# A change to a kernel

A Trainium2 kernel in Tile for eight cores. Each change is traced through the code before it is run; then its result is given, and at the end why.

## The inputs

From the reference program:

~~~python
kernel_name = 'mk_conv_preact_d1_conv_nhwc64_9be2af'
_drawn_inputs = setup_float32
def setup_float32(seed: int = 0):
    np.random.seed(seed)
    _w = jnp.asarray
    def _rec_inputs():
        import jax
        import jax.numpy as jnp
        _gk = jax.random.key(0)
        x = -0.0001246 + 0.9999 * jax.random.normal(jax.random.fold_in(_gk, 1), (8192, 9, 9, 64), jnp.float32)
        return x
    x = _rec_inputs()
    def _L0_conv_setup():
        import jax, jax.numpy as jnp
        import numpy as np
        WS, STRIDE, GRID, HW = (3, 2, 4, 9)
        HEADS, HEAD_DIM, DIM = (4, 16, 64)
        INNER = HEADS * HEAD_DIM
        BATCH = 8192
        _RI = (np.arange(GRID) * STRIDE)[:, None] + np.arange(WS)[None, :]
        _coords = np.array([[x, y] for x in range(WS) for y in range(WS)])
        _REL = _coords[None, :, :] - _coords[:, None, :] + (WS - 1)
        key = jax.random.key(0)
        ks = jax.random.split(key, 6)
        return {'x': jax.random.normal(ks[0], (BATCH, HW, HW, DIM), jnp.float32), 'w_qkv': jax.random.normal(ks[1], (3 * INNER, DIM), jnp.float32) * 0.05, 'pos_embedding': jax.random.normal(ks[2], (2 * WS - 1, 2 * WS - 1), jnp.float32), 'w1': jax.random.normal(ks[3], (DIM // 2, INNER), jnp.float32) * 0.05, 'b1': jnp.zeros((DIM // 2,), jnp.float32), 'ln_g': jnp.ones((DIM // 2,), jnp.float32), 'ln_b': jnp.zeros((DIM // 2,), jnp.float32), 'w2': jax.random.normal(ks[4], (DIM, DIM // 2), jnp.float32) * 0.05, 'b2': jnp.zeros((DIM,), jnp.float32)}
    _L0_conv_all = _L0_conv_setup()
    _L0_conv_in = {k: v for k, v in _L0_conv_all.items() if k in ('w_qkv', 'pos_embedding', 'w1', 'b1', 'ln_g', 'ln_b', 'w2', 'b2', )}
    del _L0_conv_all
    return {
        "x": x,
        "L0_conv_w_qkv": _L0_conv_in["w_qkv"],
        "L0_conv_pos_embedding": _L0_conv_in["pos_embedding"],
        "L0_conv_w1": _L0_conv_in["w1"],
        "L0_conv_b1": _L0_conv_in["b1"],
        "L0_conv_ln_g": _L0_conv_in["ln_g"],
        "L0_conv_ln_b": _L0_conv_in["ln_b"],
        "L0_conv_w2": _L0_conv_in["w2"],
        "L0_conv_b2": _L0_conv_in["b2"],
    }
def setup_float32(seed=0):
    import zlib
    import numpy as np
    out = dict(_drawn_inputs(seed))
    spreads = {'L0_conv_b1': (0.0, 0.1),
     'L0_conv_ln_g': (1.0, 0.2),
     'L0_conv_ln_b': (0.0, 0.442),
     'L0_conv_b2': (0.0, 0.1)}
    factors = {}
    for name, (base, spread) in spreads.items():
        noise = np.random.default_rng([zlib.crc32(name.encode()), seed]).standard_normal(out[name].shape)
        drawn = base * np.exp(spread * noise) if base else spread * noise
        out[name] = jnp.asarray(drawn.astype(out[name].dtype))
    for name, factor in factors.items():
        out[name] = (out[name] * factor).astype(out[name].dtype)
    return out
def setup_inputs():
    return {k: jnp.asarray(v).astype(jnp.bfloat16) for k, v in setup_float32(0).items()}
~~~

## The kernel

This version passes the check below.

~~~python
import numpy as np
import concourse.bass as bass
from concourse import mybir
from concourse.libnrt import PhysicalAddress
from concourse.replica_groups import get_dma_mask_from_physical, logical_to_physical_core_id
BF = mybir.dt.bfloat16
F32 = mybir.dt.float32
ACT = mybir.ActivationFunctionType
ALU = mybir.AluOpType
AX = mybir.AxisListType
NCORE = 8
T = 128
ROOT = (2, 3) + (4,) * 5
PEER = (2, 3) + (4,) * 7
BLK = 32
LOG_MAX = 27.5
SUM_MAX = 2.0 ** 62
def input_shard_spec():
    return {}
def _consts():
    c = {}
    a = np.arange(128)
    for nb in (2, 3, 4):
        c[f"perm{nb}"] = np.eye(128, dtype=np.float32)[:, :32 * nb]
        c[f"perm{nb}"][:32 * nb] = np.eye(32 * nb)[(16 * nb * (a // 16 % 2) + 16 * (a // 32) + a % 16)[:32 * nb]]
    c["ident"] = np.eye(128, dtype=np.float32)
    p = np.arange(128)
    sec, ch = p // 64, p % 64
    same = (ch[:, None] // 2 == ch[None, :] // 2).astype(np.float32)
    c["gsum0"] = same * (sec[:, None] == 0)
    c["gsum1"] = same
    blk = (p[:, None] // 32 == p[None, :] // 32).astype(np.float32)
    c["mean32"] = blk / 32.0
    c["cent32"] = np.eye(128, dtype=np.float32) - blk / 32.0
    z = np.zeros((108, 16, 64), np.float32)
    for m in range(16):
        for h in range(4):
            z[27 * h:27 * h + 27, m, 16 * h + m] = 1.0
    c["zden"] = z.reshape(108, 1024)
    oh = np.zeros((25, 36, 27), np.float32)
    mk = np.zeros((27, 36), np.float32)
    for gx in range(4):
        for r in range(3):
            for s in range(3):
                col = gx * 9 + r * 3 + s
                for rj in range(3):
                    for sj in range(3):
                        j = rj * 9 + 2 * gx + sj
                        oh[(rj - r + 2) * 5 + (sj - s + 2), col, j] = 1.0
                        mk[j, col] = 1.0
    c["oneh"] = oh.reshape(25, 972)
    c["wmask"] = mk
    c["wneg"] = np.tile((mk - 1.0) * np.float32(1e30), (4, 1)).astype(np.float32)
    return c
def _widen(nc, acc, v):
    nc.vector.tensor_tensor(out=acc, in0=v, in1=acc, op=ALU.max)
    nc.vector.scalar_tensor_tensor(out=acc, in0=v, scalar=-1.0, in1=acc, op0=ALU.mult, op1=ALU.max)
class K:
    pass
def _setup(tc, nc, ins, k, pool, spool, pp, dpool):
    cn = _consts()
    scr = k.px.tile([128, 5184], BF, name="scr", tag="x")
    used = [0]
    def scratch(p, n):
        used[0] += n
        return scr[0:p, used[0] - n:used[0]]
    def const(name, temp=False):
        a = cn[name]
        d = nc.inline_tensor(a, name="cst_" + name)
        t = scratch(*a.shape) if temp else pool.tile(list(a.shape), BF, name="c_" + name)[:]
        nc.gpsimd.dma_start(out=t, in_=d[:, :])
        return t
    k.ident = const("ident")
    k.perm = {nb: const(f"perm{nb}") for nb in (2, 3, 4)}
    k.gsum0 = const("gsum0")
    k.gsum1 = const("gsum1")
    k.mean32 = const("mean32")
    cent = const("cent32", True)
    k.zden = const("zden")
    oneh = const("oneh", True)
    wmask = const("wmask", True)
    wq, w1, w2 = ins["L0_conv_w_qkv"], ins["L0_conv_w1"], ins["L0_conv_w2"]
    wqs = pool.tile([64, 3, 64], BF, name="wqs")
    nc.sync.dma_start(out=wqs[:], in_=wq[:, :].rearrange("(t o) c -> o t c", t=3))
    k.wbd = []
    for t in range(3):
        pt = pp.tile([128, 2, 1024], BF, name="ptw", tag="h")
        nc.tensor.transpose(pt[0:64, 0, 0:64], wqs[:, t, :], k.ident[0:64, 0:64])
        nc.tensor.transpose(pt[64:128, 0, 0:64], wqs[:, t, :], k.ident[0:64, 0:64])
        wb = pool.tile([128, 128], BF, name=f"wbd{t}")
        nc.vector.memset(wb[:], 0.0)
        for z in (0, 64):
            dst, src = wb[z:z + 64, z:z + 64], pt[z:z + 64, 0, 0:64]
            if t < 2:
                dst, src = dst.rearrange("p (d h) -> p h d", h=4), src.rearrange("p (h d) -> p h d", h=4)
            nc.vector.tensor_copy(out=dst, in_=src)
        k.wbd.append(wb)
    w1s = pool.tile([32, 64], BF, name="w1s")
    nc.sync.dma_start(out=w1s[:], in_=w1[:, :])
    pw = pp.tile([128, 2, 512], F32, name="pw1", tag="h")
    nc.tensor.matmul(pw[0:64, 0, 0:32], lhsT=w1s[:], rhs=cent[0:32, 0:32], start=True, stop=True)
    w1r = scratch(64, 288).rearrange("p (r o) -> p r o", o=32)
    nc.vector.tensor_copy(out=w1r, in_=pw[0:64, 0:1, 0:32].to_broadcast([64, 9, 32]))
    dr = dpool.tile([576, 32], BF, name="w1rep")
    nc.sync.dma_start(out=dr[:, :].rearrange("(c r) o -> c r o", r=9), in_=w1r)
    gt = scratch(128, 288).rearrange("p (r o) -> p r o", o=32)
    for hf in range(2):
        nc.sync.dma_start(out=gt[64 * hf:64 * hf + 64], in_=dr[:, :].rearrange("(i p) o -> p i o", p=64))
    k.wrot = pool.tile([128, 17, 32], BF, name="wrot")
    nc.vector.memset(k.wrot[:], 0.0)
    for r in range(9):
        nc.sync.dma_start(out=k.wrot[r:128:9, r:r + 9], in_=gt[r:128:9])
    k.zero = pool.tile([128, 128], BF, name="zero")
    nc.vector.memset(k.zero[:], 0.0)
    k.o2 = pool.tile([128, 17, 256], BF, name="o2")
    nc.vector.memset(k.o2[:].rearrange("p a b -> p (a b)").bitcast(mybir.dt.uint32), 0)
    w2s = pool.tile([64, 32], BF, name="w2s")
    nc.sync.dma_start(out=w2s[:], in_=w2[:, :])
    k.w2bd = pool.tile([128, 256], BF, name="w2bd")
    nc.vector.memset(k.w2bd[:], 0.0)
    pt2 = pp.tile([128, 2, 1024], BF, name="ptw2", tag="h")
    for cl in range(4):
        nc.tensor.transpose(pt2[32 * cl:32 * cl + 32, 0, 0:64], w2s[:], k.ident[0:64, 0:64])
    for cl in range(4):
        nc.vector.tensor_copy(out=k.w2bd[32 * cl:32 * cl + 32, 64 * cl:64 * cl + 64], in_=pt2[32 * cl:32 * cl + 32, 0, 0:64])
    vb = pool.tile([128, 3], BF, name="vb")
    for j, nm in enumerate(("L0_conv_b1", "L0_conv_ln_g", "L0_conv_ln_b")):
        for cl in range(4):
            nc.scalar.dma_start(out=vb[32 * cl:32 * cl + 32, j:j + 1], in_=ins[nm][:].unsqueeze(1))
    pb = pp.tile([128, 2, 512], F32, name="pb", tag="h")
    nc.tensor.matmul(pb[:, 0, 0:1], lhsT=cent, rhs=vb[:, 0:1], start=True, stop=True)
    k.vec = pool.tile([128, 4], F32, name="vec")
    nc.vector.tensor_copy(out=k.vec[:, 0:1], in_=pb[:, 0, 0:1])
    nc.vector.tensor_copy(out=k.vec[:, 1:3], in_=vb[:, 1:3])
    nc.vector.memset(k.vec[:, 3:4], 1e-5)
    k.b1c, k.lng, k.lnb, k.eps = (k.vec[:, j:j + 1] for j in range(4))
    k.b2 = pool.tile([128, 64], BF, name="b2")
    nc.sync.dma_start(out=k.b2[:], in_=ins["L0_conv_b2"][:].unsqueeze(0).to_broadcast([128, 64]))
    pos = pool.tile([25, 1], BF, name="pos")
    nc.sync.dma_start(out=pos[:], in_=ins["L0_conv_pos_embedding"][:, :].rearrange("a b -> (a b)").unsqueeze(1))
    pe = pp.tile([128, 2, 512], F32, name="pe", tag="h")
    for col in range(36):
        nc.tensor.matmul(pe[0:27, 0, col:col + 1], lhsT=oneh[:, 27 * col:27 * col + 27],
                         rhs=pos[:], start=True, stop=True)
    k.biasv = pool.tile([27, 36], F32, name="biasv")
    nc.vector.tensor_copy(out=k.biasv[:], in_=pe[0:27, 0, 0:36])
    ef = pool.tile([27, 36], F32, name="ef")
    nc.scalar.activation(out=ef[:], in_=k.biasv[:], func=ACT.Exp)
    k.expb = pool.tile([108, 36], BF, name="expb")
    eb = pool.tile([27, 36], BF, name="eb")
    nc.vector.tensor_tensor(out=eb[:], in0=ef[:], in1=wmask, op=ALU.mult)
    for h in range(4):
        nc.sync.dma_start(out=k.expb[27 * h:27 * h + 27], in_=eb[:])
    k.lmax = pool.tile([128, 144], F32, name="lmax")
    nc.gpsimd.memset(k.lmax[:], 0.0)
    _widen(nc, k.lmax[0:27, 0:36], k.biasv[:])
    k.flags = pool.tile([1, NCORE * 128], F32, name="flags")
    nc.gpsimd.memset(k.flags[:], 0.0)
    k.flag = pool.tile([128, 1], F32, name="flag")
    k.verdict = pool.tile([1, 1], mybir.dt.int32, name="verdict")
    k.kbd = []
    k.vbd = []
    k.xt = []
    for j in range(2):
        if j == 0:
            kb = pool.tile([128, 216 * 32 + 640], BF, name="kbd")
            nc.gpsimd.memset(kb[:].bitcast(mybir.dt.uint32), 0)
            k.kbd += [kb, kb]
        vb_ = pool.tile([108, 2, 2, 4, 2, 64, 4], BF, name=f"vbd{j}")
        nc.vector.memset(vb_[:].rearrange("p a b c d e f -> p (a b c d e f)").bitcast(mybir.dt.uint32), 0)
        k.vbd.append(vb_)
        x_ = pool.tile([128, 64, T], BF, name=f"xt{j}")
        nc.gpsimd.memset(x_[:, 45:64].rearrange("p a b -> p (a b)").bitcast(mybir.dt.uint32), 0)
        k.xt.append(x_)
    nc.scalar.preload_act_table_set("natural_log_exp_and_others")
    k.blkno = 0
class _Tile:
    def __init__(self, tc, nc, k, t, nblk, xsrc):
        self.tc, self.nc, self.k, self.t, self.xsrc = tc, nc, k, t, xsrc
        self.nblk, self.n = nblk, 32 * nblk
        self.xt = k.xt[t % 2][:].rearrange("p a b -> p (a b)")[:, 0:64 * self.n].rearrange("p (q i) -> p q i", i=self.n)
    def load(self):
        self.x = self.k.px.tile([T, 5184], BF, name="x", tag="x")
        self.nc.sync.dma_start(out=self.x[0:self.n], in_=self.xsrc)
    def transpose(self, u):
        nc, k, n = self.nc, self.k, self.n
        c0 = 16 * u
        nq = min(16, 45 - c0)
        xv = self.x[0:n].rearrange("p (a c) -> p a c", c=64)
        pt = k.pg.tile([128, 2048], BF, name="pt", tag="g")
        for j in range(nq):
            for s in range(2):
                nc.tensor.transpose(pt[64 * s:64 * s + 64, j * 128:j * 128 + n], xv[:, c0 + j + 36 * s, :], k.perm[self.nblk][0:n])
        nc.vector.tensor_copy(out=self.xt[:, c0:c0 + nq, :], in_=pt[:, 0:nq * 128].rearrange("p (a b) -> p a b", b=128)[:, :, 0:n])
    def _stat(self, ps, q, src):
        self.nc.tensor.matmul(ps[:, 0:self.n], lhsT=(self.k.gsum0 if q < 9 else self.k.gsum1), rhs=src, start=(q == 0), stop=(q == 44))
    def mean(self, u):
        nc, k, n = self.nc, self.k, self.n
        if u == 0:
            self.ps = k.pg.tile([128, 1024], F32, name="pstat", tag="g")
        for q in range(8 * u, min(45, 8 * u + 8)):
            self._stat(self.ps, q, self.xt[:, q, :])
        if u == 5:
            self.m = k.psm.tile([128, T], BF, name="m")
            nc.scalar.activation(out=self.m[:, 0:n], in_=self.ps[:, 0:n], func=ACT.Copy, scale=1.0 / 162.0)
    def centre(self, u):
        nc, k, n = self.nc, self.k, self.n
        c0 = 9 * u
        xs = self.xt[:, c0:c0 + 9]
        nc.vector.tensor_tensor(out=xs, in0=xs, in1=self.m[:, None, 0:n].to_broadcast([128, 9, n]), op=ALU.subtract)
        if u < 4:
            dst = self.x[:, 1152 * u:1152 * u + 1152].rearrange("p (q i) -> p q i", i=T)[:, :, 0:n]
        else:
            self.sq = k.psq.tile([128, 9, T], BF, name="sq")
            dst = self.sq[:, :, 0:n]
        nc.gpsimd.tensor_tensor(out=dst, in0=xs, in1=xs, op=ALU.mult)
    def var(self, u):
        nc, k, n = self.nc, self.k, self.n
        if u == 0:
            self.ps = k.pg.tile([128, 1024], F32, name="pstat2", tag="g")
        for q in range(9 * u, 9 * u + 9):
            self._stat(self.ps, q, self.x[:, 128 * q:128 * q + n] if q < 36 else self.sq[:, q - 36, 0:n])
        if u == 4:
            lv = k.psm.tile([128, T], F32, name="lv")
            nc.scalar.activation(out=lv[:, 0:n], in_=self.ps[:, 0:n], func=ACT.Ln, scale=1.0 / 162.0, bias=k.eps)
            self.rs = k.psm.tile([128, T], BF, name="rs")
            nc.scalar.activation(out=self.rs[:, 0:n], in_=lv[:, 0:n], func=ACT.Exp, scale=-0.5)
    def norm(self, u):
        xs = self.xt[:, 9 * u:9 * u + 9]
        self.nc.vector.tensor_tensor(out=xs, in0=xs, in1=self.rs[:, None, 0:self.n].to_broadcast([128, 9, self.n]), op=ALU.mult)
    def reload(self):
        self.r = self.k.px.tile([T, 5184], BF, name="xr", tag="x")
        self.nc.sync.dma_start(out=self.r[0:self.n], in_=self.xsrc)
    def bias2(self, u):
        n = self.n
        xv = self.r[0:n].rearrange("p (a c) -> p a c", c=64)[:, 27 * u:27 * u + 27]
        self.nc.gpsimd.tensor_tensor(out=xv, in0=xv, in1=self.k.b2[0:n, None, :].to_broadcast([n, 27, 64]), op=ALU.add)
    def gelu(self, lo=0, hi=None):
        nc, k = self.nc, self.k
        hi = hi or self.n
        gf = self.g[:, lo:hi].rearrange("p a b -> p (a b)")
        nc.scalar.activation(out=gf, in_=gf, func=ACT.Gelu, scale=k.lng, bias=k.lnb)
        nc.scalar.preload_act_table_set("natural_log_exp_and_others")
    def out(self, u, lo=0, hi=None):
        nc, k = self.nc, self.k
        hi = hi or self.n
        xv = self.r[lo:hi].rearrange("p (y x c) -> p y x c", x=9, c=64)
        pt = k.pg.tile([128, 1024], F32, name="pw2", tag="g")
        pt = pt[lo:hi]
        if u < 5:
            for ex in range(4):
                nc.tensor.matmul(pt[:, 256 * ex:256 * ex + 256], lhsT=self.g[:, lo:hi, 5 * u + ex], rhs=k.w2bd[:], start=True, stop=True)
            ny = 2 if u < 4 else 1
            dst = xv[:, 2 * u:2 * u + ny, 0:8].rearrange("p y (a b) c -> p y a (b c)", b=2)
            src = pt.rearrange("p (a y f) -> p y a f", a=4, y=2)[:, 0:ny]
            nc.vector.tensor_tensor(out=dst, in0=src, in1=dst, op=ALU.add)
        else:
            w2 = k.w2bd[:].rearrange("p (y x c) -> p y x c", y=2, x=2)[:, :, 0, :]
            for ey in range(4):
                nc.tensor.matmul(pt[:, 128 * ey:128 * ey + 128].rearrange("p (a b) -> p a b", b=64),
                                 lhsT=self.g[:, lo:hi, 5 * ey + 4], rhs=w2, start=True, stop=True)
            nc.tensor.matmul(pt[:, 512:576], lhsT=self.g[:, lo:hi, 24], rhs=w2[:, 0], start=True, stop=True)
            dst = xv[:, :, 8, :]
            nc.vector.tensor_tensor(out=dst, in0=pt[:, 0:576].rearrange("p (a b) -> p a b", b=64), in1=dst, op=ALU.add)
SG = (3, 3, 3, 3, 2, 2)
class _Block:
    def __init__(self, nc, k, tl, B, b):
        self.nc, self.k, self.tl, self.b = nc, k, tl, b
        self.kbd, self.vbd = k.kbd[B % 2], k.vbd[B % 2]
    def qk(self, u):
        nc, k = self.nc, self.k
        if u == 0:
            self.q = k.pq.tile([128, 45, 32], BF, name="q")
            self.kk = k.pk.tile([128, 45, 32], BF, name="k")
        xb = self.tl.xt[:, 0:45].rearrange("p q (m b n) -> p q m b n", m=2, n=16)[:, :, :, self.b]
        pt = k.pg.tile([128, 2, 512], F32, name="pqk", tag="g")
        jobs = (((0, 0), (0, 15)), ((1, 0), (1, 15)), ((1, 30), (0, 30)))[u]
        for bank, (which, c0) in enumerate(jobs):
            nc.tensor.matmul(pt[:, bank, 0:480].rearrange("p (q m n) -> p q m n", m=2, n=16), lhsT=k.wbd[which][:],
                             rhs=xb[:, c0:c0 + 15], start=True, stop=True)
        qd, kd = (z[:].rearrange("p (a q) i -> p a (q i)", a=3) for z in (self.q, self.kk))
        if u == 0:
            nc.scalar.activation(out=qd[:, 0:2], in_=pt[:, :, 0:480], func=ACT.Copy)
        elif u == 1:
            nc.vector.tensor_copy(out=kd[:, 0:2], in_=pt[:, :, 0:480])
        else:
            nc.vector.tensor_copy(out=kd[:, 2], in_=pt[:, 0, 0:480])
            nc.scalar.activation(out=qd[:, 2], in_=pt[:, 1, 0:480], func=ACT.Copy)
    def kdiag(self):
        kd = self.kbd[:, 0:216 * 32].rearrange("p (g h f) -> p g h f", g=2, h=4)
        kf = self.kk[:].rearrange("p q i -> p (q i)")
        for h in range(4):
            src = kf[h:128:4, 0:864]
            src = bass.AP(tensor=src.tensor, offset=src.offset, ap=[list(src.ap[0]), [576, 2], [1, 864]])
            self.nc.sync.dma_start(out=kd[h:128:4, :, h], in_=src)
    def v(self, u, dve):
        nc, k = self.nc, self.k
        if u == 0:
            self.vs = k.pv.tile([90, 4, 2, 64, 4], BF, name="vs")
        M = 128 if self.tl.nblk == 4 else 90
        xp = self.tl.xt[:, 0:M // 2].rearrange("p q (m i) -> p (q m) i", m=2)
        pt = k.pg.tile([128, 1024], F32, name="pv", tag="g")
        pv = pt[:].rearrange("p (a s c f) -> p a s c f", a=2, s=2, c=4)
        for j in range(8):
            nc.tensor.matmul(pv[0:M, j // 4, :, j % 4], lhsT=xp[:, :, 16 * self.b + 8 * u + j], rhs=k.wbd[2][:], start=True, stop=True)
        dst, src = self.vs[:, 2 * u:2 * u + 2].rearrange("p a s f c -> p (a s) c f"), pv[0:90].rearrange("p a s c f -> p (a s) c f")
        if dve:
            nc.vector.tensor_copy(out=dst, in_=src)
        else:
            nc.scalar.activation(out=dst, in_=src, func=ACT.Copy)
    def vdiag(self):
        for gyy in range(2):
            for h in range(4):
                for im in range(2):
                    s0 = 36 * gyy + im
                    self.nc.sync.dma_start(
                        out=self.vbd[27 * h:27 * h + 27, im, gyy].rearrange("p a s f c -> p (a s) (f c)")[:, :, 64 * h:64 * h + 64],
                        in_=self.vs[s0:s0 + 53:2].rearrange("p a s f c -> p (a s) (f c)")[:, :, 64 * h:64 * h + 64])
    def _scores(self, u):
        nc, k = self.nc, self.k
        if u == 0:
            self.p = k.pp_.tile([108, 16, 2, 144], BF, name="p")
        n0, nn = sum(SG[:u]), SG[u]
        qv = self.q[:].rearrange("p (y x) i -> p y x i", x=9)
        sp = k.pg.tile([128, 2, 512], F32, name="s", tag="g")
        for n in range(nn):
            for im in range(2):
                for gyy in range(2):
                    for s in range(2):
                        img = 16 * im + n0 + n
                        co = ((n * 2 + im) * 2 + gyy) * 36
                        base = qv[64 * s:64 * s + 64, 2 * gyy:2 * gyy + 3, :, img]
                        ap = [list(z) for z in base.ap]
                        rows, cols = ap[1], ap[2]
                        mvap = bass.AP(tensor=base.tensor, offset=base.offset,
                                       ap=[ap[0], [cols[0] * 2, 4], [rows[0], 3], [cols[0], 3]])
                        k0 = gyy * 108 * 32 + img
                        nc.tensor.matmul(sp[:, s, co:co + 36], lhsT=self.kbd[64 * s:64 * s + 64, k0:k0 + 127 * 32 + 1:32],
                                         rhs=mvap, start=True, stop=True)
        return sp, self.p[:, n0:n0 + nn].rearrange("p n m (s f) -> p s (n m) f", s=2), nn
    def score(self, u):
        sp, pv, nn = self._scores(u)
        self.nc.scalar.activation(out=pv, in_=sp[0:108, :, 0:nn * 144].rearrange("p s (a f) -> p s a f", f=72), func=ACT.Exp, scale=0.25)
    def score_shifted(self, u, pool, biasm):
        nc, k = self.nc, self.k
        sp, pv, nn = self._scores(u)
        w = nn * 36
        ts = pool.tile([108, 8 * w], F32, name="ts", tag="ts")
        nc.vector.tensor_scalar(out=ts[:].rearrange("p (s f) -> p s f", s=2), in0=sp[0:108, :, 0:nn * 144], scalar1=0.25, scalar2=None, op0=ALU.mult)
        tv = ts[:].rearrange("p (a f) -> p a f", f=36)
        nc.vector.tensor_tensor(out=tv, in0=tv, in1=biasm[:, None, :].to_broadcast([108, 8 * nn, 36]), op=ALU.add)
        tb = pool.tile([108, 8 * w], BF, name="tb", tag="tb")
        nc.vector.tensor_copy(out=tb[:], in_=ts[:])
        p1 = k.pg.tile([128, 2048], BF, name="p1", tag="g")
        for c in range(8):
            nc.tensor.transpose(p1[0:w, 128 * c:128 * c + 108], tb[:, w * c:w * c + w], k.ident[0:108, 0:108])
        rows = p1[0:w, 0:1024].rearrange("p (c z) -> p c z", c=8)[:, :, 0:108].rearrange("p c (h j) -> p c h j", h=4)
        mx = pool.tile([108, 8, 4], F32, name="mx", tag="mx")
        nc.vector.tensor_reduce(out=mx[0:w], in_=rows, axis=AX.X, op=ALU.max)
        me = pool.tile([108, 8, 4, 27], BF, name="me", tag="me")
        nc.vector.tensor_copy(out=me[0:w], in_=mx[0:w].unsqueeze(3).to_broadcast([w, 8, 4, 27]))
        p2 = k.pg.tile([128, 2048], BF, name="p2", tag="g")
        for c in range(8):
            nc.tensor.transpose(p2[0:108, 128 * c:128 * c + w], me[0:w, c].rearrange("p h j -> p (h j)"), k.ident[0:w, 0:w])
        t8 = ts[:].rearrange("p (c f) -> p c f", c=8)
        nc.vector.tensor_tensor(out=t8, in0=t8, in1=p2[0:108, 0:1024].rearrange("p (c z) -> p c z", c=8)[:, :, 0:w], op=ALU.subtract)
        nc.scalar.activation(out=pv, in_=ts[:].rearrange("p (s a f) -> p s a f", s=2, f=72), func=ACT.Exp)
    def weigh(self, u):
        nc, k = self.nc, self.k
        n0, nn = sum(SG[:u]), SG[u]
        fl = self.p[:, n0:n0 + nn].rearrange("p n m (u f) -> p (n m u) f", f=36)
        nc.vector.tensor_tensor(out=fl, in0=fl, in1=k.expb[:, None, :].to_broadcast([108, nn * 8, 36]), op=ALU.mult)
    def den(self):
        nc, k = self.nc, self.k
        pd = k.pg.tile([128, 1024], F32, name="pden", tag="g")
        for n in range(16):
            for im in range(2):
                nc.tensor.matmul(pd[64 * im:64 * im + 64, 0:144], lhsT=k.zden[:, 64 * n:64 * n + 64], rhs=self.p[:, n, im, :],
                                 start=(n == 0), stop=(n == 15))
        lden = self.lden = k.psm.tile([128, 144], F32, name="lden")
        nc.vector.tensor_scalar(out=lden[:], in0=pd[:, 0:144], scalar1=SUM_MAX, scalar2=1.0 / SUM_MAX, op0=ALU.min, op1=ALU.max)
        nc.scalar.activation(out=lden[:], in_=lden[:], func=ACT.Ln)
        rec = k.psm.tile([128, 144], BF, name="rec")
        nc.scalar.activation(out=rec[:], in_=lden[:], func=ACT.Exp, scale=-1.0)
        self.sd = k.pd.tile([8, 16 * 144], BF, name="recd")
        nc.scalar.dma_start(out=self.sd[:].rearrange("c (n f) -> (c n) f", f=144), in_=rec[:])
    def watch(self):
        _widen(self.nc, self.k.lmax[:], self.lden[:])
    def spread(self):
        k = self.k
        self.rb = k.prb.tile([128, 16, 144], BF, name="rb")
        self.nc.scalar.dma_start(out=self.rb[:].rearrange("p n f -> p (n f)"), in_=self.sd[:].unsqueeze(1).to_broadcast([8, 16, 2304]))
    def av(self, u):
        nc, k = self.nc, self.k
        if u == 0:
            self.o = k.po.tile([128, 9, 16, 16], BF, name="o")
        n0, nn = 6 * u, (6, 6, 4)[u]
        h = nn // 2
        pn = k.pg.tile([128, 2, 512], F32, name="pn", tag="g")
        for n in range(n0, n0 + nn):
            for gy in range(4):
                for im in range(2):
                    co = (n - n0) % h * 144 + gy * 36
                    nc.tensor.matmul(pn[64 * im:64 * im + 64, (n - n0) // h, co:co + 36],
                                     lhsT=self.vbd[:, im, gy % 2, n // 4, gy // 2, :, n % 4],
                                     rhs=self.p[:, n, im, 36 * gy:36 * gy + 36], start=True, stop=True)
        nc.vector.tensor_tensor(out=self.o[:, :, n0:n0 + nn].rearrange("p i (a n) w -> p a (n w) i", a=2),
                                in0=pn[:, :, 0:144 * h].rearrange("p a (w i) -> p a w i", i=9),
                                in1=self.rb[:, n0:n0 + nn].rearrange("p (a n) (w i) -> p a (n w) i", a=2, i=9), op=ALU.mult)
    def rotate(self):
        k = self.k
        for r in range(9):
            self.nc.gpsimd.dma_start(out=k.o2[r:128:9, r:r + 9], in_=self.o[r:128:9].rearrange("p i n w -> p i (n w)"))
    def fold(self):
        nc, k = self.nc, self.k
        self.hp = k.ph.tile([128, 2, 512], F32, name="hp", tag="h")
        for im in range(2):
            z = slice(64 * im, 64 * im + 64)
            nc.tensor.matmul(self.hp[:, im, 0:400], lhsT=k.zero[z], rhs=k.o2[z].rearrange("p a b -> p (a b)")[:, 0:400],
                             start=True, stop=False, skip_group_check=True)
        todo = [[[] for _ in range(4)] for _ in range(2)]
        for im in range(2):
            for j in range(17):
                r, s = divmod((j - im) % 9, 3)
                cls = 2 * (r % 2) + s % 2
                todo[im][cls].append((j, r // 2, s // 2))
        while any(todo[0]) or any(todo[1]):
            for cls in range(4):
                for im in range(2):
                    if not todo[im][cls]:
                        continue
                    j, dr, ds = todo[im][cls].pop(0)
                    hv = self.hp[32 * cls:32 * cls + 32, im, 0:400].rearrange("p (n y x) -> p n y x", y=5, x=5)
                    nc.tensor.matmul(hv[:, :, dr:dr + 4, ds:ds + 4], lhsT=k.wrot[64 * im:64 * im + 64, j],
                                     rhs=k.o2[64 * im:64 * im + 64, j].rearrange("p (n y x) -> p n y x", y=4, x=4),
                                     start=False, stop=not todo[im][cls], skip_group_check=True)
    def square(self):
        nc, k = self.nc, self.k
        self.hs = k.pln.tile([128, 2, 400], BF, name="hs")
        nc.scalar.activation(out=self.hs[:], in_=self.hp[:, :, 0:400], func=ACT.Square, bias=k.b1c)
        self.hc = k.pln.tile([128, 2, 400], BF, name="hc")
        nc.vector.tensor_scalar(out=self.hc[:], in0=self.hp[:, :, 0:400], scalar1=k.b1c, scalar2=None, op0=ALU.add)
    def norm(self):
        nc, k = self.nc, self.k
        for im in range(2):
            nc.tensor.matmul(self.hp[:, im, 0:400], lhsT=k.mean32, rhs=self.hs[:, im], start=True, stop=True)
        nc.scalar.activation(out=self.hp[:, :, 0:400], in_=self.hp[:, :, 0:400], func=ACT.Ln, bias=k.eps)
        rs = k.pln.tile([128, 2, 400], BF, name="hrs")
        nc.scalar.activation(out=rs[:], in_=self.hp[:, :, 0:400], func=ACT.Exp, scale=-0.5)
        if self.b == 0:
            self.tl.g = k.pgl.tile([128, T, 25], BF, name="g")
        gv = self.tl.g[:, 32 * self.b:32 * self.b + 32].rearrange("p (m n) e -> p m (n e)", m=2)
        nc.gpsimd.tensor_tensor(out=gv, in0=self.hc[:], in1=rs[:], op=ALU.mult)
def _pools(tc, es, k):
    def sb(name, bufs):
        return es.enter_context(tc.sbuf_pool(name=name, bufs=bufs))
    k.pc = sb("pc", 1)
    k.px = sb("px", 3)
    k.pq = sb("pq", 1)
    k.pk = sb("pk", 1)
    k.pv = sb("pv", 1)
    k.pp_ = sb("pp", 2)
    k.prb = sb("prb", 1)
    k.po = sb("po", 2)
    k.pgl = sb("pgl", 2)
    k.pln = sb("pln", 1)
    k.psq = sb("psq", 1)
    k.psm = sb("psm", 2)
    k.ph = es.enter_context(tc.psum_pool(name="ph", bufs=1))
    k.pg = es.enter_context(tc.psum_pool(name="pg", bufs=3))
    k.pd = es.enter_context(tc.tile_pool(name="pd", bufs=2, space=bass.MemoryType.DRAM))
def _shifted_pass(tc, nc, ins, k, x2, outf, n):
    with tc.sbuf_pool(name="pz", bufs=1) as pz:
        wneg = nc.inline_tensor(_consts()["wneg"], name="cst_wneg")
        biasm = pz.tile([108, 36], F32, name="biasm")
        neg = pz.tile([108, 36], F32, name="neg")
        nc.sync.dma_start(out=neg[:], in_=wneg[:, :])
        for h in range(4):
            nc.sync.dma_start(out=biasm[27 * h:27 * h + 27], in_=k.biasv[:])
        nc.vector.tensor_tensor(out=biasm[:], in0=biasm[:], in1=neg[:], op=ALU.add)
        with tc.For_i(0, n, 1) as i:
            tl = _Tile(tc, nc, k, 0, 4, x2[bass.ds(i * T, T), :])
            tl.load()
            for fn, nu in ((tl.transpose, 3), (tl.mean, 6), (tl.centre, 5), (tl.var, 5), (tl.norm, 5)):
                for u in range(nu):
                    fn(u)
            for b in range(4):
                bl = _Block(nc, k, tl, b, b)
                for u in range(3):
                    bl.qk(u)
                bl.kdiag()
                for u in range(2):
                    bl.v(u, False)
                bl.vdiag()
                for u in range(6):
                    bl.score_shifted(u, pz, biasm)
                bl.den()
                bl.spread()
                for u in range(3):
                    bl.av(u)
                bl.rotate()
                bl.fold()
                bl.square()
                bl.norm()
            tl.reload()
            for u in range(3):
                tl.bias2(u)
            tl.gelu()
            for u in range(6):
                tl.out(u)
            nc.sync.dma_start(out=outf[bass.ds(i * T, T), :], in_=tl.r[:])
def main_loop(tc, nc, k, sizes, xsrc, groups, send, collect, flags):
    nt, nb = len(sizes), sum(sizes)
    first = [sum(sizes[:t]) for t in range(nt + 1)]
    tl = [_Tile(tc, nc, k, t, sizes[t], xsrc(32 * first[t], 32 * sizes[t])) for t in range(nt)]
    bl = [_Block(nc, k, tl[t], first[t] + b, b) for t in range(nt) for b in range(sizes[t])]
    plan = {}
    def on(B, when, fn):
        plan.setdefault((B, when), []).append(fn)
    def units(fn, us):
        return [lambda u=u: fn(u) for u in us]
    for t in range(nt):
        F, L = first[t], sizes[t]
        if t + 1 < nt:
            f = tl[t + 1]
            work = ([units(f.transpose, range(3))],
                    [[lambda f=f: [f.mean(u) for u in range(6)]], units(f.centre, range(5))],
                    [[lambda f=f: [f.var(u) for u in range(5)]], units(f.norm, range(5))])
            place = {2: (0, 0, 0), 3: (0, 0, 1), 4: (0, 1, 2)}[L]
            for w, b in zip(work, place):
                for part in w:
                    for fn in part:
                        on(F + b, "extra", fn)
        if t + 2 < nt:
            on(F + L - 1, "extra", tl[t + 2].load)
        z, E = tl[t], F + L
        if t < nt - 2:
            on(E + 1, "extra", z.reload)
            for fn in units(z.bias2, range(3)):
                on(E + 2, "extra", fn)
            on(E + 2, "gelu", z.gelu)
            for u in range(6):
                on(E + 3 + u // 3, "extra", lambda z=z, u=u: z.out(u))
            for g, ranks in enumerate(groups[0] if t else groups[1]):
                on(E + 4 + g, "leave", lambda t=t, ranks=ranks: send(t, tl[t].r, 0, tl[t].n, ranks))
        elif t == nt - 2:
            on(E, "extra", z.reload)
            for fn in units(z.bias2, range(3)):
                on(E + 1, "extra", fn)
            on(E + 1, "gelu", z.gelu)
            for u in range(6):
                on(E + 2, "extra", lambda z=z, u=u: z.out(u))
            for g, ranks in enumerate(groups[1]):
                on(E + 2 + g, "leave", lambda t=t, ranks=ranks: send(t, tl[t].r, 0, T, ranks))
        else:
            on(F + 1, "extra", z.reload)
            for fn in units(z.bias2, range(3)):
                on(F + 2, "extra", fn)
            for g, (lo, hi) in enumerate(((0, 64), (64, 96), (96, 128))):
                on(E - 1 + g, "end", lambda z=z, lo=lo, hi=hi: z.gelu(lo, hi))
                for u in range(6):
                    on(E - 1 + g, "end", lambda z=z, u=u, lo=lo, hi=hi: z.out(u, lo, hi))
                on(E - 1 + g, "leave", lambda t=t, lo=lo, hi=hi: send(t, tl[t].r, lo, hi, sum(groups[0], ())))
    f = tl[0]
    f.load()
    tl[1].load()
    for u in range(3):
        f.transpose(u)
    for u in range(6):
        f.mean(u)
    for u in range(5):
        f.centre(u)
    for u in range(5):
        f.var(u)
    for u in range(5):
        f.norm(u)
    for u in range(3):
        bl[0].qk(u)
    bl[0].kdiag()
    for u in range(2):
        bl[0].v(u, False)
    bl[0].vdiag()
    def at(B):
        return bl[B] if 0 <= B < nb else None
    def step(B):
        cur, prv, old, nxt = at(B), at(B - 1), at(B - 2), at(B + 1)
        collect(B, 0)
        for u in range(3):
            if cur:
                cur.score(2 * u)
                cur.score(2 * u + 1)
            if prv:
                prv.av(u)
            if cur:
                cur.weigh(2 * u)
                cur.weigh(2 * u + 1)
        if nxt:
            for u in range(3):
                nxt.qk(u)
            nxt.kdiag()
        collect(B, 1)
        if old:
            old.fold()
            old.square()
        if prv:
            prv.rotate()
        if cur:
            cur.den()
        extra = plan.get((B, "extra"), [])
        gelu = plan.get((B, "gelu"), [])
        work = []
        if nxt:
            work.append(lambda: nxt.v(0, bool(gelu)))
        work += extra[:1]
        if old:
            work.append(old.norm)
        if cur:
            work += [cur.spread, cur.watch]
        work += gelu
        if nxt:
            work += [lambda: nxt.v(1, bool(gelu)), nxt.vdiag]
        work += extra[1:] + plan.get((B, "end"), []) + plan.get((B, "leave"), [])
        for fn in work:
            fn()
    for B in range(nb + 2):
        step(B)
        if B == nb:
            flags()
def _chip_root(arm):
    rank = arm.logical % NCORE
    phys = logical_to_physical_core_id(arm.logical - rank, arm.node_id_4)
    pa = PhysicalAddress.from_phys(phys, node_id=arm.node_id_4)
    return rank, pa, get_dma_mask_from_physical(arm.pa.phys, phys)
def _mask_of(arm, rank):
    src = logical_to_physical_core_id(arm.logical - arm.logical % NCORE + rank, arm.node_id_4)
    dst = logical_to_physical_core_id(arm.logical - arm.logical % NCORE, arm.node_id_4)
    return get_dma_mask_from_physical(src, dst)
FULL = ((0, 1, 2), (3, 4), (5, 6, 7))
SHORT = ((0, 1, 2, 3, 4), (5, 6, 7))
N0, N1 = 32 * sum(ROOT), 32 * sum(PEER)
def _departures():
    nt, nb = len(PEER), sum(PEER)
    d = []
    for t in range(nt - 1):
        E = sum(PEER[:t + 1])
        groups = FULL if 0 < t < nt - 2 else SHORT
        d += [(E + (4 if t < nt - 2 else 2) + g, t, 0, 32 * PEER[t], r) for g, r in enumerate(groups)]
    d += [(nb - 1 + g, nt - 1, lo, hi, sum(FULL, ())) for g, (lo, hi) in enumerate(((0, 64), (64, 96), (96, 128)))]
    return sorted(d)
def _send(tc, cc, sem, t, r, lo, hi, ranks, recv):
    for arm in tc.SwitchCoreId([mybir.EngineType.Pool]):
        rank, pa, mask = _chip_root(arm)
        if rank and rank in ranks:
            cc.remote_dma(recv[t][rank - 1, lo:hi], r[lo:hi], remote_sem=sem, pid=pa.pnc,
                          routing_id=pa.rid, dma_engine_mask=mask)
def _arrived(tc, cc, sem, dest, ranks):
    for arm in tc.SwitchCoreId([mybir.EngineType.Pool]):
        if arm.logical % NCORE == 0:
            inc = sum(bin(_mask_of(arm, r)).count("1") for r in ranks if r)
            cc.wait_inc(sem, inc, acquire=dest)
class _Gather:
    def __init__(self, tc, nc, cc, sems, recv, outf):
        self.tc, self.nc, self.cc, self.sems, self.recv, self.outf = tc, nc, cc, sems, recv, outf
        self.due, self.pend, self.begun = _departures(), [], False
    def arrive(self, until):
        if self.due and not self.begun and self.due[0][0] <= until:
            self.cc.wait_entry_barrier(synchronizes=[self.recv[0][:]])
            self.begun = True
        while self.due and self.due[0][0] <= until:
            _, t, lo, hi, ranks = self.due.pop(0)
            ranks = [r for r in ranks if r]
            _arrived(self.tc, self.cc, self.sems[(t, lo, ranks[0])], [self.recv[t][r - 1, lo:hi] for r in ranks], ranks)
            self.pend += [(t, r, i, min(hi, i + 64)) for r in ranks for i in range(lo, hi, 64)]
    def store(self, n):
        for t, r, a, b in self.pend[:n]:
            row = N0 + (r - 1) * N1 + 32 * sum(PEER[:t])
            self.nc.sync.dma_start(out=self.outf[row + a:row + b, :], in_=self.recv[t][r - 1, a:b])
        del self.pend[:n]
def _send_flags(tc, cc, sem, k, recvf):
    for arm in tc.SwitchCoreId([mybir.EngineType.Pool]):
        rank, pa, mask = _chip_root(arm)
        if rank:
            cc.remote_dma(recvf[rank - 1], k.flag[:], remote_sem=sem, pid=pa.pnc,
                          routing_id=pa.rid, dma_engine_mask=mask)
def _collect_flags(tc, nc, cc, sem, k, recvf):
    _arrived(tc, cc, sem, [recvf[:]], range(1, NCORE))
    nc.gpsimd.dma_start(out=k.flags[:, 128:], in_=recvf[:].rearrange("r p o -> o (r p)"))
    nc.gpsimd.dma_start(out=k.flags[:, 0:128], in_=k.flag[:])
def _flag(nc, k):
    nc.vector.tensor_reduce(out=k.flag[:], in_=k.lmax[:], axis=AX.X, op=ALU.max)
def _verdict(nc, k):
    nc.vector.tensor_reduce(out=k.flag[0:1], in_=k.flags[:], axis=AX.X, op=ALU.max)
    nc.vector.tensor_scalar(out=k.verdict[:], in0=k.flag[0:1], scalar1=LOG_MAX, scalar2=None, op0=ALU.is_le)
def kernel(tc, ins, outs):
    from contextlib import ExitStack
    nc = tc.nc
    pid = nc.partition_id()
    k = K()
    with ExitStack() as es, nc.allow_low_precision(reason="bf16 storage"):
        _pools(tc, es, k)
        x2 = ins["x"][:, :, :, :].rearrange("b h w c -> b (h w c)")
        outf = outs[0][:, :, :, :].rearrange("b h w c -> b (h w c)")
        pdr = es.enter_context(tc.tile_pool(name="pdr", bufs=1, space=bass.MemoryType.DRAM))
        recv = [pdr.tile([NCORE - 1, 32 * n, 5184], BF, name=f"recv{t}") for t, n in enumerate(PEER)]
        recvf = pdr.tile([NCORE - 1, 128, 1], F32, name="recvf")
        keys = [(t, lo, [r for r in ranks if r][0]) for _, t, lo, hi, ranks in _departures()] + ["flags"]
        cc = es.enter_context(tc.collective(replica_groups=[list(range(NCORE))], shared_outs=[r[:] for r in recv] + [recvf[:]], sems=len(keys)))
        sems = dict(zip(keys, cc.sems))
        _setup(tc, nc, ins, k, k.pc, None, k.ph, k.pd)
        with tc.manual_schedule():
            with tc.If(pid < 1) as cmp:
                ga = _Gather(tc, nc, cc, sems, recv, outf)
                pace = sum(PEER) / sum(ROOT)
                def gather(B, when):
                    if when == 0:
                        ga.arrive(pace * B - 2)
                    ga.store((2, 3)[when])
                def store(t, r, lo, hi, ranks):
                    row = 32 * sum(ROOT[:t])
                    nc.sync.dma_start(out=outf[row + lo:row + hi, :], in_=r[lo:hi])
                own = ((0,),)
                main_loop(tc, nc, k, ROOT, lambda o, n: x2[o:o + n, :], (own, own), store, gather, lambda: _flag(nc, k))
                ga.store(99)
                _collect_flags(tc, nc, cc, sems["flags"], k, recvf)
                _verdict(nc, k)
                ga.arrive(999)
                ga.store(999)
            with cmp.Else():
                peer = nc.s_assert_within(pid, 1, NCORE - 1, skip_runtime_bounds_check_because="core 0 takes the other arm")
                def send(t, r, lo, hi, ranks):
                    _send(tc, cc, sems[(t, lo, [r for r in ranks if r][0])], t, r, lo, hi, ranks, recv)
                def report():
                    _flag(nc, k)
                    nc.vector.memset(k.verdict[:], 1)
                    _send_flags(tc, cc, sems["flags"], k, recvf)
                main_loop(tc, nc, k, PEER, lambda o, n: x2[bass.ds(peer * N1 + (N0 - N1 + o), n), :], (FULL, SHORT), send, lambda B, when: None, report)
            ok = nc.values_load(k.verdict[0:1, 0:1], min_val=0, max_val=1)
            with tc.If(ok < 1):
                _shifted_pass(tc, nc, ins, k, x2, outf, 64)
def bench_kernel(tc, ins, outs):
    from contextlib import ExitStack
    nc = tc.nc
    k = K()
    sizes = (2, 3) + (4,) * NT
    with ExitStack() as es, nc.allow_low_precision(reason="bf16 storage"):
        _pools(tc, es, k)
        _setup(tc, nc, ins, k, k.pc, None, k.ph, k.pd)
        x2 = ins["x"][:, :, :, :].rearrange("b h w c -> b (h w c)")
        outf = outs[0][:, :, :, :].rearrange("b h w c -> b (h w c)")
        def store(t, r, lo, hi, ranks):
            row = 32 * sum(sizes[:t])
            nc.sync.dma_start(out=outf[row + lo:row + hi, :], in_=r[lo:hi])
        with tc.manual_schedule():
            main_loop(tc, nc, k, sizes, lambda o, n: x2[o:o + n, :], (((0,),), ((0,),)), store, lambda B, when: None, lambda: _flag(nc, k))
~~~

## The check

Each version is built for the chip and then run in the instruction-level simulator with its race detector on. The run must end, and the outputs must be finite and agree with the reference within bounds. A version can fail by a data race, a semaphore race, a deadlock, NaN or inf, wrong values, a read of memory that it has not written, or a refusal by the build. The simulator fills memory that was never written with NaN and refuses most reads of bytes that still belong to an earlier tile. Tile gives a tile its slot at its first write; tiles of one tag take their slots in the order in which the code first writes them, while other ready work may be reordered; a deadlock over slots is found when the kernel is built.

## Change 1, to the kernel above

~~~diff
--- before.py
+++ after.py
@@ -241,9 +241,10 @@
         gf = self.g[:, lo:hi].rearrange("p a b -> p (a b)")
         nc.scalar.activation(out=gf, in_=gf, func=ACT.Gelu, scale=k.lng, bias=k.lnb)
         nc.scalar.preload_act_table_set("natural_log_exp_and_others")
-    def out(self, u, lo=0, hi=None):
+    def out(self, u, lo=0, hi=None, pool=False):
         nc, k = self.nc, self.k
         hi = hi or self.n
+        self.lo = lo
         xv = self.r[lo:hi].rearrange("p (y x c) -> p y x c", x=9, c=64)
         pt = k.pg.tile([128, 1024], F32, name="pw2", tag="g")
         pt = pt[lo:hi]
@@ -253,7 +254,7 @@
             ny = 2 if u < 4 else 1
             dst = xv[:, 2 * u:2 * u + ny, 0:8].rearrange("p y (a b) c -> p y a (b c)", b=2)
             src = pt.rearrange("p (a y f) -> p y a f", a=4, y=2)[:, 0:ny]
-            nc.vector.tensor_tensor(out=dst, in0=src, in1=dst, op=ALU.add)
+            self._add(dst, src, pool)
         else:
             w2 = k.w2bd[:].rearrange("p (y x c) -> p y x c", y=2, x=2)[:, :, 0, :]
             for ey in range(4):
@@ -261,7 +262,19 @@
                                  lhsT=self.g[:, lo:hi, 5 * ey + 4], rhs=w2, start=True, stop=True)
             nc.tensor.matmul(pt[:, 512:576], lhsT=self.g[:, lo:hi, 24], rhs=w2[:, 0], start=True, stop=True)
             dst = xv[:, :, 8, :]
-            nc.vector.tensor_tensor(out=dst, in0=pt[:, 0:576].rearrange("p (a b) -> p a b", b=64), in1=dst, op=ALU.add)
+            self._add(dst, pt[:, 0:576].rearrange("p (a b) -> p a b", b=64), pool)
+    def _add(self, dst, src, pool):
+        nc, k = self.nc, self.k
+        if not pool:
+            nc.vector.tensor_tensor(out=dst, in0=src, in1=dst, op=ALU.add)
+            return
+        w = 1
+        for z in src.shape[1:]:
+            w *= z
+        tmp = k.psq.tile([128, 9, T], BF, name="sq")[:].rearrange("p a b -> p (a b)")[self.lo:self.lo + src.shape[0], 0:w]
+        tmp = tmp.rearrange("p (a b c) -> p a b c", b=src.shape[2], c=src.shape[3]) if len(src.shape) == 4 else tmp.rearrange("p (a b) -> p a b", b=src.shape[2])
+        nc.scalar.activation(out=tmp, in_=src, func=ACT.Copy)
+        nc.gpsimd.tensor_tensor(out=dst, in0=tmp, in1=dst, op=ALU.add)
 SG = (3, 3, 3, 3, 2, 2)
 class _Block:
     def __init__(self, nc, k, tl, B, b):
@@ -534,33 +547,33 @@
         if t + 2 < nt:
             on(F + L - 1, "extra", tl[t + 2].load)
         z, E = tl[t], F + L
+        if t < nt - 1:
+            R = E - 1 if t < nt - 2 else E - 2
+            on(R, "extra", z.reload)
+            for fn in units(z.bias2, range(3)):
+                on(R + 1, "extra", fn)
         if t < nt - 2:
-            on(E + 1, "extra", z.reload)
-            for fn in units(z.bias2, range(3)):
-                on(E + 2, "extra", fn)
-            on(E + 2, "gelu", z.gelu)
-            for u in range(6):
-                on(E + 3 + u // 3, "extra", lambda z=z, u=u: z.out(u))
-            for g, ranks in enumerate(groups[0] if t else groups[1]):
-                on(E + 4 + g, "leave", lambda t=t, ranks=ranks: send(t, tl[t].r, 0, tl[t].n, ranks))
-        elif t == nt - 2:
-            on(E, "extra", z.reload)
-            for fn in units(z.bias2, range(3)):
-                on(E + 1, "extra", fn)
             on(E + 1, "gelu", z.gelu)
             for u in range(6):
-                on(E + 2, "extra", lambda z=z, u=u: z.out(u))
-            for g, ranks in enumerate(groups[1]):
-                on(E + 2 + g, "leave", lambda t=t, ranks=ranks: send(t, tl[t].r, 0, T, ranks))
+                on(E + 2 + u // 2 * 2 // 3, "extra", lambda z=z, u=u: z.out(u))
+            for g, ranks in enumerate(groups[0] if t else groups[1]):
+                on(E + 3 + g, "leave", lambda t=t, ranks=ranks: send(t, tl[t].r, 0, tl[t].n, ranks))
+        elif t == nt - 2:
+            for lo, hi, B in ((0, 64, E - 1), (64, 128, E + 1)):
+                on(B, "gelu", lambda z=z, lo=lo, hi=hi: z.gelu(lo, hi))
+                for u in range(6):
+                    on(B + u // 3, "extra", lambda z=z, u=u, lo=lo, hi=hi: z.out(u, lo, hi))
+                on(B + 1, "leave", lambda t=t, lo=lo, hi=hi: send(t, tl[t].r, lo, hi, sum(groups[0], ())))
         else:
             on(F + 1, "extra", z.reload)
             for fn in units(z.bias2, range(3)):
                 on(F + 2, "extra", fn)
-            for g, (lo, hi) in enumerate(((0, 64), (64, 96), (96, 128))):
-                on(E - 1 + g, "end", lambda z=z, lo=lo, hi=hi: z.gelu(lo, hi))
+            on(E - 1, "end", lambda z=z: z.gelu(0, 64))
+            on(E + 1, "end", lambda z=z: z.gelu(64, 128))
+            for B, lo, hi in ((E, 0, 64), (E + 1, 64, 96), (E + 1, 96, 128)):
                 for u in range(6):
-                    on(E - 1 + g, "end", lambda z=z, u=u, lo=lo, hi=hi: z.out(u, lo, hi))
-                on(E - 1 + g, "leave", lambda t=t, lo=lo, hi=hi: send(t, tl[t].r, lo, hi, sum(groups[0], ())))
+                    on(B, "end", lambda z=z, u=u, lo=lo, hi=hi: z.out(u, lo, hi, u % 3 == 2))
+                on(B, "end", lambda t=t, lo=lo, hi=hi: send(t, tl[t].r, lo, hi, sum(groups[0], ())))
     f = tl[0]
     f.load()
     tl[1].load()
@@ -639,13 +652,12 @@
 SHORT = ((0, 1, 2, 3, 4), (5, 6, 7))
 N0, N1 = 32 * sum(ROOT), 32 * sum(PEER)
 def _departures():
-    nt, nb = len(PEER), sum(PEER)
+    nt, nb, every = len(PEER), sum(PEER), sum(FULL, ())
     d = []
-    for t in range(nt - 1):
-        E = sum(PEER[:t + 1])
-        groups = FULL if 0 < t < nt - 2 else SHORT
-        d += [(E + (4 if t < nt - 2 else 2) + g, t, 0, 32 * PEER[t], r) for g, r in enumerate(groups)]
-    d += [(nb - 1 + g, nt - 1, lo, hi, sum(FULL, ())) for g, (lo, hi) in enumerate(((0, 64), (64, 96), (96, 128)))]
+    for t in range(nt - 2):
+        d += [(sum(PEER[:t + 1]) + 3 + g, t, 0, 32 * PEER[t], r) for g, r in enumerate(FULL if t else SHORT)]
+    d += [(nb - 4, nt - 2, 0, 64, every), (nb - 2, nt - 2, 64, 128, every)]
+    d += [(nb, nt - 1, 0, 64, every), (nb + 1, nt - 1, 64, 96, every), (nb + 1, nt - 1, 96, 128, every)]
     return sorted(d)
 def _send(tc, cc, sem, t, r, lo, hi, ranks, recv):
     for arm in tc.SwitchCoreId([mybir.EngineType.Pool]):
~~~

### Trace

Step 1. The diff in order.
- `out` gains `pool=False` and stores `self.lo`. Both of its final adds now go through `_add`.
- `_add` is new. With `pool` set it takes a `psq` tile named `sq`, copies PSUM into it on ScalarE, and adds on GpSimd into `self.r`.
- `main_loop`: reload and bias2 move earlier (R = E-1, or E-2 for t = nt-2). For t < nt-2, gelu moves to E+1, out to E+2 and E+3, and sends to E+3+g.
- `main_loop`, t = nt-2: the work is split in halves (0, 64) at E-1 and (64, 128) at E+1. Gelu goes in "gelu" at B, out in "extra" at B + u//3, and the send in "leave" at B+1.
- `main_loop`, t = nt-1: two gelus at E-1 and E+1, three outs at E, E+1 and E+1, with the sends now in "end".
- `_departures` is rewritten to match, which changes the `sems` keys and arrival steps.

Step 2. `_add`: are the operands legal? ScalarE may read PSUM, `tmp` is SBUF, and GpSimd sees only `tmp` and `dst`, both SBUF. That agrees with the Trainium skill's PSUM page, which bars GpSimd from PSUM. At u = 2, `src` is [p, 2, 4, 128], so w = 1024 of the 1152 elements. At u = 5, w = 9*64 = 576. Only u = 2 and u = 5 satisfy `u % 3 == 2`, and partitions start at `self.lo`, which `out` sets just before. The shapes fit. The one-slot `sq` is written and then read by the next two instructions, so each use ends before the next begins. Its last use by `centre` is long past when the last tile runs.

Step 3. Slots of tag "x" (three), PEER = (2, 3, 4 x 7), nt = 9, nb = 33, first = 0, 2, 5, 9, 13, 17, 21, 25, 29. Order of first writes: scr, x0, x1, x2 (step 1), r0 (step 1), x3 (4), r1 (4), x4 (8), r2 (8), and so on.
- x3 needs a tile three back released: x1, finished in step 0.
- r1 needs x2. `place` for L = 3 is (0, 0, 1), so var of tile 2 runs at step 3, before step 4.
- x4 at step 8 needs r0, whose last send is at E+3+1 = 6.
- Middle, t = 3 (E = 13): x5 and r3 at 12. x5 needs r1, last sent at 5+5 = 10. r3 needs x4, whose var runs at step 10.
- End: x8 and r6 at 24, r7 at 27, r8 at 30. r7 needs r5 (E = 21, last send 26). r8 needs x8, whose var runs at step 26.
Every release precedes its successor in the issued order, so no cycle arises here.

Step 4. Semaphore keys. `send` looks up `(t, lo, 1)` for all-rank groups. For t = 7 these are (7, 0) and (7, 64), sent at steps 29 and 31; `_departures` lists nb-4 = 29 and nb-2 = 31. For t = 8 they are (8, 0), (8, 64) and (8, 96) at 33, 34 and 34, matching nb, nb+1 and nb+1. For t = 0, SHORT supplies keys 1 and 5; t = 1..6 use FULL. Each lookup exists, and each key has one send per peer.

Step 5. Does each `out` follow its `gelu` and `norm`? The order inside `step` decides. The list `work` is built as v(0), `work += extra[:1]`, then `work.append(old.norm)`, spread and watch, `work += gelu`, v(1) and vdiag, then `extra[1:]`, "end" and "leave". So the first "extra" entry of a step runs before that step's norm and gelu.
For t < nt-2, gelu is at E+1 and the first out at E+2, a step later. g is complete by then: block E-1 is `old` at step E+1 and is normed before gelu in `work`. That closes by the step number.

Step 6. t = nt-2 = 7, first half, B = 28. `old` is block 26 (b = 1), so `old.norm` fills g[32:64]; block 25 was normed at 27. `gelu(0, 64)` follows. The list at (28, "extra") is: tile 6's out(4) and out(5) (E = 25, E+3 = 28), then tile 7's three bias2, then tile 7's out(0..2). The entry that jumps ahead is tile 6's out(4), whose gelu ran at step 26. Tile 7's outs come from `extra[1:]`, after gelu. Step 29 begins with out(3, 0, 64), whose gelu was at 28. The first half is sound.

Step 7. Second half, B = E+1 = 30: what is first in (30, "extra")? Contributors, in registration order:
- t <= 5: their last extra is no later than E+3 = 24.
- t = 6: outs at 27 and 28, bias at 25; nothing at 30.
- t = 7: statistics of tile 8 at 25 and 26, reload at 27, bias at 28, first-half outs at 28 and 29, then out(0), out(1), out(2) of (64, 128) at 30.
- t = 8: `on(F + 1, "extra", z.reload)` at 30, registered after these.
So `extra[:1]` is `z.out(0, 64, 128)`. In step 30 it is issued before `old.norm` (block 28, b = 3) and before `gelu(64, 128)`.

Step 8. What does that call read? `lhsT=self.g[:, lo:hi, 5 * u + ex]` with lo = 64, hi = 128, u = 0 and ex = 0..3. Images 64..95 were written by block 27's norm at step 29, but no gelu has touched them. Images 96..127 are written only by `gv = self.tl.g[:, 32 * self.b:32 * self.b + 32]` with b = 3, which is block 28's norm, later in this same step. Nothing else writes those columns in this tile: the earlier gelu covers 0..63 only.
Can the dependency tracking reorder it correctly? It follows the order written, and here the read precedes the write, so the norm becomes a later writer that waits for the matmul. `manual_schedule` surrounds the loop; no printed line reorders it, and a reorder across that dependency would be wrong.

Step 9. What lies in those bytes? `k.pgl` has two slots, so tile 7's g reuses tile 5's slot. Tile 7 has never written columns 96..127, which still hold tile 5's data. The check refuses such a read. Core 0 has the same shape: ROOT has nt = 7, nb = 25, t = 5, F = 17, E = 21, second half at B = 22. Tile 4's outs are at 19 and 20, and tile 6's reload at 22 is registered later, so out(0, 64, 128) again leads its step, before block 20's norm.

Step 10. Last tile. `gelu(0, 64)` at "end" of 32 follows block 30's norm in that step. `gelu(64, 128)` at 34 follows block 32's norm, and its outs are registered after it in the "end" list. The loop runs to step nb+1 = 34. Nothing is stale there.

Step 11. Weighing. Steps 7 to 9 give a fault that is certain on every core and schedule: a matmul reads from images 96..127 of the g tile before that tile has written them. Had the read been allowed, ungated and stale rows would have given wrong values, but the refused read comes first. The other places closed. The forecast is a read of bytes that still belong to an earlier tile.

Verdict before the run: it reads memory that it has not written, or goes out of bounds (chance of passing: 4 in 100).

### Result

The version read memory that it had not written, or went out of bounds.

~~~text
concourse.bass_interp.WorkerFailure: Worker process crashed during simulation: 2 (exit code 1), 3 (exit code 1), 4 (exit code 1), 5 (exit code 1), 6 (exit code 1), 7 (exit code 1), 8 (exit code 1)
Worker 2 raised RuntimeError: Attempt to read data for sbuf tensor g_31934 (id: 732) accessed memory that's potentially conflicting with
- g_27014 (line 464, id: 630)
~~~

## Trying a fix

Step 7 found this fault: `out(0, 64, 128)` leads `extra[:1]`, ahead of block 28's norm. Worker 2's message fits step 9, with `g_31934` being read over bytes that likely belong to tile 5's `g_27014`. A repair must put these outs after `work += gelu`; "end" always is, and still precedes "leave".

~~~diff
--- before.py
+++ after.py
@@ -563,5 +563,5 @@
                 on(B, "gelu", lambda z=z, lo=lo, hi=hi: z.gelu(lo, hi))
                 for u in range(6):
-                    on(B + u // 3, "extra", lambda z=z, u=u, lo=lo, hi=hi: z.out(u, lo, hi))
+                    on(B + u // 3, "end", lambda z=z, u=u, lo=lo, hi=hi: z.out(u, lo, hi))
                 on(B + 1, "leave", lambda t=t, lo=lo, hi=hi: send(t, tl[t].r, lo, hi, sum(groups[0], ())))
         else:
~~~

Both halves' outs now follow norm and gelu in their step, on peers and on core 0, and precede the send in "leave". At step 30 the leading entry becomes tile 8's `reload`; r8 needs x8, whose statistics are finished by 27. At 31 `bias2` leads, after that reload. Keys and the semaphore count stay. The remaining risk is a fault hidden behind the first, most likely in the Pool adds or the split sends, neither of which shows a slip in the code. Chance of passing: 84 in 100.

The patched version passed the check.

The pass confirms that the order of calls was the fault; the patched version was not run on a chip. Moving the outs to "end" cures the second half. The first half's outs were already behind their gelu; for them the move only puts `out(3, 0, 64)`, which led step 29 on the peers and step 21 on core 0, behind that step's norm. The split halves, the earlier reload and the Pool adds all stay. The mended line also serves core 0's tile 5 at step 22.

## Why change 1 failed

The order of the list `work` in `step` decides: `work += extra[:1]` comes before `work.append(old.norm)` and `work += gelu`, while "end" comes after both. The rule that bytes of an earlier tile may not be read comes from the check. Before the change, every `out` in an "extra" list stood at least a step later than its `gelu`, at E+2 against E+1 for tile nt-2, so leading the list did no harm. A chip would multiply stale and ungated rows and give wrong values (not run).

The trace in hindsight. The forecast was right, and by the real cause. Steps 7 to 9 decided it: the head of (30, "extra") runs before block 28's norm.

False in step 3: "r3 needs x4, whose var runs at step 10". Tile 4's var is placed at tile 3's F + 2 = 11. Also false in step 3: "r8 needs x8, whose var runs at step 26"; it is 27. False in step 7: "statistics of tile 8 at 25 and 26"; they run at 25, 26 and 27. Too strong in step 8: "Nothing else writes those columns in this tile"; `gelu(64, 128)` rewrites them in place, but only after that norm. The slot conclusion, the head of the list and the early read survive all four.

The pass of the patched version bears out that the order was the fault and that no second one lay behind it in this check. Worker 1 is not named in the message, so the result leaves core 0 in the failing version open, although its arm has the same order. Tile 5 as the earlier owner is likely, since the message gives tile names without block numbers. No step rested on left-out lines.

To carry over. When work is moved to the same step as its producer, check where each list runs inside the step: here the first "extra" entry runs before that step's norm and gelu, so find which entry heads the list for each tile.
